# A change to a kernel

A Trainium2 kernel in raw Bass. Each change is traced through the code before it is run; then its result is given, and at the end why.

## The inputs

From the reference program:

~~~python
kernel_name = 'mk_recurrent_d1_jaxref_r8_870a1b'
~~~

The reference program's inputs, by name, type and shape:

~~~text
L0_attn_x: float32 [16, 256, 128]
L0_attn_w_q: float32 [128, 128]
L0_attn_w_k: float32 [8, 128]
L0_attn_w_v: float32 [8, 128]
L0_attn_w_out: float32 [128, 128]
L0_attn_softmax_scale: float32 [1]
L0_ffn_norm_scale: float32 [128]
L0_ffn_gate_w: float32 [128, 8]
L0_ffn_gate_b: float32 [8]
L0_ffn_mlp1_w: float32 [8, 128, 512]
L0_ffn_mlp1_b: float32 [8, 512]
L0_ffn_mlp2_w: float32 [8, 256, 128]
L0_ffn_mlp2_b: float32 [8, 128]
~~~

## The kernel

This version passes the check below. Parts that the changes do not touch are left out, as marked.

~~~python
from contextlib import ExitStack
import math
import numpy as np
import concourse.bass as bass
from concourse import mybir
from concourse.alu_op_type import AluOpType as ALU
ACT = mybir.ActivationFunctionType
F32 = mybir.dt.float32
BF16 = mybir.dt.bfloat16
I32 = mybir.dt.int32
AX = mybir.AxisListType.X
P = 128
B, S, D = 16, 256, 128
HEADS = 16
DK = D // HEADS
TOKENS = B * S
TILES = TOKENS // P
E, INNER, TOPK = 8, 256, 2
LIMIT, ALPHA, EPS = 7.0, 1.702, 1e-5
# ... lines 20 to 22 left out
HU = HEADS // 2
# ... lines 24 to 26 left out
KALL, KTOP = 96, 93
QS = 8
ROWS = 2 * P
# ... lines 30 to 38 left out
PADS = EB // PAD_TILES
CHUNKS = ((0, 2), (2, 2), (4, 4), (8, 4), (12, 4), (16, 4), (20, 4), (24, 4), (28, 4))
KEYS = ((0, 4), (4, 12), (16, 16))
# ... lines 42 to 55 stand in the diff
    return w + 4 if w + 4 < len(CHUNKS) else 0
def ring_items(w):
# ... lines 58 to 61 left out
    items = exps[0] + exps[1]
# ... lines 63 to 65 left out
    if c:
        items += [("xT", c)]
    items += exps[3]
    if c:
        items += [("q", c)]
    if w == RANK_AT:
# ... lines 72 to 77 stand in the diff
    items += exps[6]
    if c:
        items += [("kv", c)]
    if w == KEYS_AT:
        items += [("keys", 1), ("keys", 2)]
    if w in LATE_KEYS_AT:
# ... lines 84 to 91 left out
BEFORE_EXPERTS = len(FIRST_ITEMS) + sum(len(ring_items(w)) for w in range(EXPERTS_W))
RING = FIRST_ITEMS + [item for w in range(LAST_W + 1) for item in ring_items(w)]
RING_NO = {item: i for i, item in enumerate(RING)}
X_BANK = BEFORE_EXPERTS % 3
WIDE_FROM = len(FIRST_ITEMS) + sum(len(ring_items(w)) for w in range(UNITS))
WIDE_BANKS = (3, 4, 5, 6, WIDE_FROM % 3, (WIDE_FROM + 1) % 3, (WIDE_FROM + 2) % 3)
def ring_bank(item):
    i = RING_NO[item]
    return i % 3 if i < WIDE_FROM else WIDE_BANKS[(i - WIDE_FROM) % 7]
# ... lines 101 to 104 left out
def y_bank(v):
    return (X_BANK + 1 + (v + BLOCKS) % 2) % 3
def build(nc, x, wq, w24, wout, nscale, gate_b, w1, b1, w2, b2, scale, out):
    ctx = ExitStack()
    with ctx:
        def sb(name, shape, dt=F32):
            return ctx.enter_context(nc.sbuf_tensor(name, shape, dt))
# ... lines 112 to 118 stand in the diff
        rows = sb("rows", [P, TILES, TOPK, ROW])
        x_all = rows[:, :, :, :].rearrange("p t k c -> p (t k c)")[:, 0:TILES * D].rearrange("p (t d) -> p t d", d=D)
        s_b = sb("s_b", [P, 9, 2 * D])
# ... lines 122 to 131 stand in the diff
        ns_col = sb("ns_col", [P, 1])
        gb_row = sb("gb_row", [P, E])
        sc_col = sb("sc_col", [P, 1])
        ident = sb("ident", [P, P])
        ident_b = sb("ident_b", [P, P], BF16)
        before = sb("before", [P, P], BF16)
        ones_b = sb("ones_b", [P, P], BF16)
# ... lines 139 to 144 left out
        mv = sb("mv", [P, TILES, 2])
        lnb = sb("lnb", [P, 9, TILES])
        rstd, rms = lnb[:, 0, :], lnb[:, 1, :]
        kvg = sb("kvg", [P, TILES, 24])
        k_rows = key_mem[:, :].bitcast(BF16)[:, 0:TILES * KALL].rearrange("p (t c) -> p t c", c=KALL)
# ... lines 150 to 155 stand in the diff
        xnT = early[:, 0:1024].rearrange("p (a c) -> p a c", a=2)
        q_all = early[:, 1024:5120]
# ... lines 158 to 180 left out
        rs = sb("rs", [P, 10, TILES])
        rt = [w2_sb[:, i * TILES * E:(i + 1) * TILES * E] for i in range(8)]
# ... lines 183 to 199 left out
        st6 = scratch[:, 1640:1640 + TILES * 6].rearrange("p (t c) -> p t c", c=6)
        k_rest = scratch[:, 1840:1840 + 16 * DK].rearrange("p (t d) -> p t d", d=DK)
        ps = ctx.enter_context(nc.psum_tensor("ps", [P, 8, 512], F32))
# ... lines 203 to 209 stand in the diff
            xs_in0 xs_in1 xs_in2 xs_in3 xs_in4 xs_in5 xs_in6 xs_in7 xs_in8 xs_in9 xs_in10 xs_in11 w_st0 w_st1 w_st2 w_st3 w_st4 w_st5 w_st6 w_st7 xsT_ps xsT_sb h_ps glu_ok lin_ok top_ok hid_ok y_ps y_ok
            y_out0 y_out1 y_out2 y_out3 y_out4 y_out5 yb_in0 yb_in1 yb_in2 xr_in f1_ok f_ok th_ok gm_ok g_ok so_ok o_ok sd_ok od_ok out_done""".split()
        m = {n: sem(n) for n in names}
        x_in = [m[f"x_in{i}"] for i in range(6)]
        q_w = [m["q_w0"], m["q_w1"]]
# ... lines 215 to 220 left out
        N_WP, N_W = 4, 3
# ... lines 222 to 232 left out
        def keys_for(tile):
            return 1 + max(i for i, (a, n) in enumerate(KEY_BANKS) if a <= tile)
# ... lines 235 to 241 stand in the diff
                if w == EXPERTS_W:
                    for q in range(-1, BLOCKS + 2):
# ... lines 244 to 251 left out
        def _(sp):
            xv = x.rearrange("(t p) d -> p t d", p=P)
            for i, (a, n) in enumerate(((0, 2), (2, 2), (4, 4), (8, 8), (16, 8), (24, 8))):
                if i == 3:
# ... lines 256 to 262 stand in the diff
                sp.dma_start(dst, src).then_inc(m["w_in"], 16)
            def write_q(i):
                if i < 1:
                    sp.wait_ge(m["qd_ok"], 1)
                else:
                    sp.wait_ge(m["qp_ok"], 4 * i)
# ... lines 269 to 308 left out
            def load_weights(q):
                s = q % W_SLOTS
                if q == 0:
                    sp.wait_ge(m["route_ok"], 1)
                    sp.wait_ge(m["qp_ok"], 4 * (len(CHUNKS) - 1))
# ... lines 314 to 319 left out
                sp.dma_start(w1_st[:, s, :], w1[bass.ds(e, 1)].rearrange("a p c -> p (a c)")).then_inc(w_st[s], 16)
            def load_sorted(q):
# ... lines 322 to 326 left out
                if q == 8:
                    sp.wait_ge(m["b1_ps"], 1)
# ... lines 329 to 331 left out
            def first_rows():
                sp.wait_ge(m["scat"], 16 * TOPK * TILES)
# ... lines 334 to 347 left out
            def attend(u, w):
                if w == EXPERTS_W - 1:
# ... lines 350 to 360 stand in the diff
                if 2 <= w < 8:
# ... lines 362 to 376 stand in the diff
                if w in W1_AT:
                    load_weights(W1_AT.index(w))
                for b in range(B):
# ... lines 380 to 391 left out
            sp.wait_ge(m["out_done"], 16 * B)
        @block.gpsimd
        def _(pool):
            gp = nc.gpsimd
            count = [0]
            def link(ins):
                count[0] += 1
                ins.then_inc(m["pool_c"], 1)
                pool.wait_ge(m["pool_c"], count[0])
# ... lines 401 to 403 left out
            gp.tensor_copy(ident_b[:, :], ident[:, :]).then_inc(m["ident_ok"], 1)
            gp.memset(k_rows[:, :, KROWS:KTOP], 0.0)
            gp.memset(k_rows[:, :, KTOP:KALL], 1.0).then_inc(m["krow_in"], 1)
            link(gp.memset(v_all[:, :, :], 0.0))
            gp.memset(v_all[:, :, 16 + DK:16 + DK + 1], 1.0).then_inc(m["v_in"], 1)
            def constants():
# ... lines 410 to 418 left out
                gp.iota(rows[:, :, :, D].bitcast(I32), pattern=[[TOPK * P, TILES], [1, TOPK]], base=0,
                        channel_multiplier=TOPK)
                for i in range(8):
                    gp.memset(pow8[:, i:i + 1], float(8 ** i))
                gp.memset(nt[:, :, :], 0.0)
                gp.memset(scan[:, :, :], 0.0).then_inc(m["const_in"], 1)
# ... lines 425 to 431 stand in the diff
                qv = q_all[:, a * P:(a + n) * P]
                pool.wait_ge(m["q_sb"], i + 1)
                if i >= 2:
                    pool.wait_ge(q_w[r], q_writes(i - 2))
                gp.tensor_copy(q_parts[:, r, 0, 0:c], qv).then_inc(m["qp_ok"], 1)
                pool.wait_ge(m["qp_ok"], done + 1)
                gp.tensor_tensor(q_rest[:, r, 0:c], qv, q_parts[:, r, 0, 0:c], ALU.subtract).then_inc(m["qp_ok"], 1)
                pool.wait_ge(m["qp_ok"], done + 2)
                gp.tensor_copy(q_parts[:, r, 1, 0:c], q_rest[:, r, 0:c]).then_inc(m["qp_ok"], 1)
                pool.wait_ge(m["qp_ok"], done + 3)
                gp.tensor_tensor(q_parts[:, r, 2, 0:c], q_rest[:, r, 0:c], q_parts[:, r, 1, 0:c],
                                 ALU.subtract).then_inc(m["qp_ok"], 1)
            def places():
                pad, src = 16 * E, 0
                pool.wait_ge(m["rank_sb"], 2)
# ... lines 447 to 460 left out
                at = rs[:, 8:10, :].rearrange("p k t -> p (k t)")
                link(gp.tensor_tensor(at, two[:, :, 0], two[:, :, 1], ALU.add))
                gp.tensor_copy(pos_i[:, :, :], rs[:, 8:10, :].rearrange("p k t -> p t k")).then_inc(m["pos_ok"], 1)
                pool.wait_ge(m["pos_ok"], 1)
            def fill_row(t, k):
                gp.tensor_tensor(rows[:, t, k, 0:D], xn_all[:, t, :], rms[:, t:t + 1].to_broadcast([P, D]), ALU.mult
                                 ).then_inc(m["row_ok"], 1)
            def scatter(t, k):
                pool.wait_ge(m["row_ok"], TOPK * t + k + 1)
# ... lines 470 to 486 left out
            for q in range(BLOCKS):
# ... lines 488 to 490 left out
                at = xs_slot(q)[:, :, D:D + 1].bitcast(I32)
# ... lines 492 to 505 left out
            def gated(b):
                pool.wait_ge(m["g_ok"], b + 1)
                pool.wait_ge(m["s_ok"], b + 1)
                gp.tensor_tensor(tokens(xn_all, b), tokens(xn_all, b), s_slot(b), ALU.mult).then_inc(m["so_ok"], 1)
            def add_x(b):
                pool.wait_ge(m["so_ok"], b + 1)
# ... lines 512 to 517 stand in the diff
                    gated(i - 4)
                add_second(i)
                if i >= 4:
                    add_x(i - 4)
            for b in range(B - 4, POOL_OUT):
# ... lines 523 to 525 left out
        def _(act):
            sc = nc.scalar
# ... lines 528 to 533 left out
            def deviation(i):
                a, n = CHUNKS[i]
                act.wait_ge(m["var_ok"], i + 1)
                sc.activation(lnb[:, 3, a:a + n], lnb[:, 2, a:a + n], ACT.Sqrt).then_inc(m["std_ok"], 1)
            def late_roots():
                a = CHUNKS[LATE][0]
                act.wait_ge(m["ms_ok"], 1)
                sc.activation(lnb[:, 3, a:TILES], lnb[:, 2, a:TILES], ACT.Sqrt).then_inc(m["std_ok"], 1)
                sc.activation(lnb[:, 5, :], lnb[:, 4, :], ACT.Sqrt).then_inc(m["rms_ok"], 1)
# ... lines 543 to 548 left out
            def evac_xT(i):
# ... lines 550 to 554 left out
                sc.activation(xnT[:, i % 2, 0:n * P], ps[:, bank, 0:n * P], ACT.Copy).then_inc(m["xT_sb"], 1)
# ... lines 556 to 567 left out
            def evac_keys(i):
# ... lines 569 to 571 left out
                sc.activation(k_stack[0:KALL, a * P:(a + n) * P], ps[0:KALL, bank, :].bitcast(BF16)[:, 0:n * P],
                              ACT.Copy).then_inc(m["kst_sb"], 1)
# ... lines 574 to 607 left out
            def evac_ranks():
                bank = ring_bank(("rank", 0))
                act.wait_ge(m["rank_ps"], 1)
                at = 16 * E + E
                sc.activation(w2_sb[:, 0:512], ps[:, bank, :], ACT.Copy).then_inc(m["rank_sb"], 1)
                act.wait_ge(m["rank_sb"], 1)
                sc.activation(scan[:, 0, at:], w2_sb[:, 0:(TILES - 1) * E], ACT.Copy).then_inc(m["rank_sb"], 1)
            def evac_b1():
                bank = ring_bank(("b1", 0))
                act.wait_ge(m["b1_ps"], 1)
# ... lines 618 to 623 stand in the diff
                if b >= 2:
                    act.wait_ge(m_in[b % 2], 16 * (b // 2))
                sc.activation(m_T[:, b % 2, :], ps[0:6 * HU, bank, 0:S // 2].bitcast(BF16), ACT.Copy).then_inc(m["mT_sb"], 1)
            def evac_o(b):
# ... lines 628 to 630 left out
                sc.activation(o_T[:, :], pv_bank, ACT.Copy).then_inc(m["oT_sb"], 1)
            def evac_onT(b):
# ... lines 633 to 636 left out
                sc.activation(o_nT[:, :], ps[:, bank, 0:S], ACT.Copy).then_inc(m["onT_sb"], 1)
            def evac_s(b):
# ... lines 639 to 642 left out
                sc.activation(s_slot(b), ps[:, bank, 0:2 * D], ACT.Copy, scale=0.5).then_inc(m["s_ok"], 1)
# ... lines 644 to 651 left out
            def exps(u, first, end):
# ... lines 653 to 658 left out
                for k in range(first, end):
                    bank = ring_bank(("exp", CH * u + k))
                    act.wait_ge(m["exp_ps"], CH * u + k + 1)
                    sc.activation(probs[:, u % 2, k, :], ps[:, bank, :], ACT.Exp).then_inc(m["exp_ok"], 1)
            def attend(u, w):
# ... lines 664 to 681 left out
                    evac_q(c)
                if w == RANK_AT:
# ... lines 684 to 689 stand in the diff
                if turned:
                    evac_s((u - 3) // 2)
# ... lines 692 to 694 left out
                if w == KEYS_AT:
# ... lines 696 to 702 left out
                if w == RANK_AT - 1:
                    act.wait_ge(m["e_ok"], 1)
                    sc.activation(rs[:, 5, :], rs[:, 4, :], ACT.Exp).then_inc(m["e_exp"], 1)
# ... lines 706 to 708 left out
            def expert(q):
                if 0 <= q < BLOCKS:
                    if q == 0:
                        act.wait_ge(m["b1_sb"], 2)
                        act.wait_ge(m["pv_ok"], EXPERTS_AT - 1)
# ... lines 714 to 716 left out
                    for c in range(2):
                        for t, i in pieces(q):
                            at = slice(c * ROWS + t * P, c * ROWS + (t + 1) * P)
                            last = sc.activation(glu[:, q % 2, at], ps[:, h_bank(q), at], ACT.Silu, bias=b1_st[:, i, c:c + 1],
                                                 scale=ALPHA)
                        last.then_inc(m["glu_ok"], 1)
                if q == BLOCKS:
                    sc.activation(root1[:, :], ones_f[:, 0:1], ACT.Exp)
                if 0 <= q + 1 < BLOCKS:
# ... lines 726 to 732 left out
                    sc.activation(xT[:, r, :], ps[:, X_BANK, 0:ROWS], ACT.Copy, scale=ns_col[:, 0:1]).then_inc(m["xsT_sb"], 1)
# ... lines 734 to 736 left out
                if 0 <= v < BLOCKS:
# ... lines 738 to 740 left out
                    for t, i in pieces(v):
                        sc.activation(ys[:, v % Y_SLOTS, t, :], ps[:, y_bank(v), t * D:(t + 1) * D],
                                      ACT.Copy, scale=xs_slot(v)[:, t, D + 1:D + 2]).then_inc(m["y_ok"], 1)
            sequence(attend, expert)
        @block.tensor
        def _(pe):
            te = nc.tensor
            pe.wait_ge(m["ident_ok"], 1)
            def ring(item):
                i = RING_NO[item]
                j = i - WIDE_FROM
                if j >= 7:
                    pe.wait_ge(*released(i - 7))
                elif j >= 4:
                    pe.wait_ge(*released(WIDE_FROM - 3 + j - 4))
                elif j >= 0:
                    pe.wait_ge(m["max_ok"], 4 * UNITS)
                elif i >= 3:
                    pe.wait_ge(*released(i - 3))
                if i == BEFORE_EXPERTS:
                    pe.wait_ge(m["xsT_sb"], BLOCKS)
                elif i == BEFORE_EXPERTS + 1:
                    pe.wait_ge(m["y_ok"], 2 * BLOCKS - 2)
                elif i == BEFORE_EXPERTS + 2:
                    pe.wait_ge(m["y_ok"], PIECES)
                return ring_bank(item)
            def turn_keys(i):
                a, n = KEY_BANKS[i]
                bank = ring(("keys", i))
                pe.wait_ge(m["krow_ok"], (1, 2, 2, 3, 3)[i])
                for t in range(n):
                    last = te.transpose(ps[0:KALL, bank, :].bitcast(BF16)[:, t * P:(t + 1) * P],
                                        k_rows[:, a + t, 0:KALL], ident_b[:, :])
                last.then_inc(m["kst_ps"], 1)
            def turn_chunk(i):
# ... lines 776 to 781 left out
                for t in range(n):
                    last = te.transpose(ps[:, bank, t * P:(t + 1) * P], xn_all[:, a + t, :], ident[:, :])
                last.then_inc(m["xT_ps"], 1)
            def queries(i, h):
# ... lines 786 to 795 left out
                last = te.matmul(ps[:, bank, cols], wq_sb[:, :], xnT[:, i % 2, cols], start=True, stop=True)
                if h == 1 or i < 2:
                    last.then_inc(m["q_ps"], 1)
            def keys_values(i):
                n = CHUNKS[i][1]
                bank = ring(("kv", i))
                for t in range(n):
                    last = te.matmul(ps[:, bank, t * 24:(t + 1) * 24], xnT[:, i % 2, t * P:(t + 1) * P],
                                     w24_sb[:, :], start=True, stop=True)
                last.then_inc(m["kv_ps"], 1)
            def scores_exp(u, k):
# ... lines 807 to 814 left out
                at = b * S + tt * P
                te.matmul(ps[:, bank, :], k_stack[0:KALL, at:at + P], qs[0:KALL, u % QS, j * 512:(j + 1) * 512],
                          start=True, stop=True).then_inc(m["exp_ps"], 1)
            def scores_max(u, r):
# ... lines 819 to 821 left out
                if r == 0:
                    pe.wait_ge(qs_in[u % QS], 16 * (u // QS) + 16)
                    pe.wait_ge(m["kst_sb"], keys_for(2 * b + 1))
# ... lines 825 to 829 left out
                for i in range(4):
                    at = (4 * (r % 2) + i) * S + st * P
                    last = te.matmul(ps[:, 3 + 2 * (n % 2) + i // 2, (i % 2) * S:(i % 2 + 1) * S], qs[0:KTOP, u % QS, at:at + P],
                                     k_stack[0:KTOP, b * S:(b + 1) * S], start=True, stop=True)
                last.then_inc(m["max_ps"], 1)
            def values(u, tt):
# ... lines 836 to 841 left out
                for j in range(4):
                    last = te.matmul(pv_bank[32 * j:32 * j + 32, :], v_all[:, 2 * b + tt, 16 - 16 * c:48 - 16 * c],
                                     probs[:, u % 2, 4 * tt + j, :], start=(c == 0 and tt == 0), stop=(c == 1 and tt == 1))
                if tt == 1:
                    last.then_inc(m["pv_ok"], 1)
            def turn_m(b):
                bank = ring(("mT", b))
                pe.wait_ge(m["mpart"], 4 * b + 4)
                for st in range(2):
                    last = te.transpose(ps[0:6 * HU, bank, 0:S // 2].bitcast(BF16)[:, st * P:(st + 1) * P],
                                        m_parts[:, b % 2, st, :, :].rearrange("p i h -> p (i h)"), ident_b[:, :])
                last.then_inc(m["mT_ps"], 1)
            def ranks():
# ... lines 855 to 857 left out
                te.matmul(ps[:, bank, 0:256], ones_b[:, :], oh_b[:, :], start=True, stop=True)
                te.matmul(ps[:, bank, 256:512], before[:, :], oh_b[:, :], start=True, stop=True).then_inc(m["rank_ps"], 1)
            def bias_columns():
                bank = ring(("b1", 0))
                pe.wait_ge(m["hot_ok"], 1)
                pe.wait_ge(m["b1_in"], 16)
# ... lines 864 to 869 stand in the diff
                    for e in range(2):
                        last = te.transpose(pv_bank[:, (2 * st + e) * P:(2 * st + e + 1) * P],
                                            o_T[:, e * S + st * P:e * S + (st + 1) * P], ident[:, :])
                last.then_inc(m["oT_ps"], 1)
            def turn_on(b):
                bank = ring(("onT", b))
                pe.wait_ge(m["on_ok"], b + 1)
                for st in range(2):
                    last = te.transpose(ps[:, bank, st * P:(st + 1) * P],
                                        o_n[:, b % 2, 2 * st:2 * st + 2, :].rearrange("p e c -> p (e c)"), ident[:, :])
                last.then_inc(m["onT_ps"], 1)
            def project(b):
                bank = ring(("s", b))
                if b == 0:
                    pe.wait_ge(m["w_in"], 16 * N_W)
                pe.wait_ge(m["onT_sb"], b + 1)
                for st in range(2):
                    last = te.matmul(ps[:, bank, st * D:(st + 1) * D], o_nT[:, st * P:(st + 1) * P], wout_sb[:, :],
                                     start=True, stop=True)
                last.then_inc(m["s_ps"], 1)
# ... lines 890 to 908 left out
            def attend(u, w):
# ... lines 910 to 928 left out
                    queries(c, 1)
                if w == RANK_AT:
# ... lines 931 to 936 stand in the diff
                scores_exp(u, 5)
                if u == UNITS - 1:
# ... lines 939 to 954 left out
            def expert(q):
                if q == -1:
                    values(EXPERTS_AT - 1, 0)
                    pe.wait_ge(*released(BEFORE_EXPERTS - 3))
                elif q == 0:
                    values(EXPERTS_AT - 1, 1)
                    pe.wait_ge(m["max_ok"], 4 * EXPERTS_W)
# ... lines 962 to 969 stand in the diff
                if q >= 1 and q % 4 == 1 and q // 4 < WORDS:
                    words.append(packed_experts(pe, q // 4))
                if 0 <= q < BLOCKS:
# ... lines 973 to 979 left out
                    for h in range(2):
                        for c in range(2):
                            for t, i in pieces(q):
                                last = te.matmul(ps[:, h_bank(q) + h, c * ROWS + t * P:c * ROWS + (t + 1) * P],
                                                 w1_st[:, i % W_SLOTS, (2 * h + c) * P:(2 * h + c + 1) * P],
                                                 xT[:, r, t * P:(t + 1) * P], start=True, stop=True)
                        last.then_inc(m["h_ps"], 1)
                if 0 <= q + 1 < BLOCKS:
                    pe.wait_ge(xs_in[(q + 1) % X_SLOTS], 16 * ((q + 1) // X_SLOTS) + 16)
                    if q + 1 >= 1:
                        pe.wait_ge(m["xsT_sb"], q + 1)
                    for t, i in pieces(q + 1):
                        last = te.transpose(ps[:, X_BANK, t * P:(t + 1) * P], xs_slot(q + 1)[:, t, 0:D], ident[:, :])
                    last.then_inc(m["xsT_ps"], 1)
                v = q - 2
                if 0 <= v < BLOCKS:
                    pe.wait_ge(m["hid_ok"], v + 1)
                    if v >= 2:
                        pe.wait_ge(m["y_ok"], 2 * (v - 2) + 2)
                    bank = y_bank(v)
# ... lines 1000 to 1009 stand in the diff
        def _(dve):
            ve = nc.vector
            count = [0]
            def link(ins):
                count[0] += 1
                ins.then_inc(m["dve"], 1)
                dve.wait_ge(m["dve"], count[0])
            def statistics(i):
                a, n = CHUNKS[i]
                dve.wait_ge(x_in[x_dma(i)], 16)
                for t in range(a, a + n):
                    last = ve.bn_stats(st6[:, t, :], xn_all[:, t, :])
                last.then_inc(m["stat"], 1)
                dve.wait_ge(m["stat"], 2 * i + 1)
                for t in range(a, a + n):
                    last = ve.bn_aggr(mv[:, t, :], st6[:, t, :])
                last.then_inc(m["stat"], 1)
                dve.wait_ge(m["stat"], 2 * i + 2)
                ve.tensor_scalar(lnb[:, 2, a:a + n], mv[:, a:a + n, 1], EPS, None, ALU.add).then_inc(m["var_ok"], 1)
# ... lines 1029 to 1038 left out
            def norm(i):
                a, n = CHUNKS[i]
                dve.wait_ge(m["rstd_ok"], i + 1)
                for t in range(a, a + n):
                    ve.tensor_scalar(xn_all[:, t, :], xn_all[:, t, :], mv[:, t, 0:1], lnb[:, 0, t:t + 1],
                                     ALU.subtract, ALU.mult).then_inc(m["xn_ok"], 1)
            def split_q(i):
# ... lines 1046 to 1052 left out
                ve.tensor_tensor(q_parts[:, i % 2, 2, 0:c], q_rest[:, i % 2, 0:c], q_parts[:, i % 2, 1, 0:c],
                                 ALU.subtract).then_inc(m["qd_ok"], 1)
            def key_rows(h):
# ... lines 1056 to 1063 left out
                ve.tensor_copy(v_all[:, a:a + n, 16:16 + DK], kvg[:, a:a + n, E + DK:24]).then_inc(m["v_ok"], 1)
# ... lines 1065 to 1067 left out
                ve.tensor_tensor(part[2], replicated(rest, 3, 2), part[1], ALU.subtract).then_inc(m["krow_ok"], 1)
# ... lines 1069 to 1077 left out
            ve.tensor_scalar(w24_sb[:, 0:E], w24_sb[:, 0:E], ns_col[:, 0:1], None, ALU.mult).then_inc(m["w24_ok"], 1)
# ... lines 1079 to 1087 left out
            def moments():
                dve.wait_ge(m["var_ok"], len(CHUNKS))
                link(ve.reciprocal(lnb[:, 6, :], lnb[:, 2, :]))
                link(ve.tensor_tensor(lnb[:, 7, :], lnb[:, 6, :], mv[:, :, 1], ALU.mult))
                ve.tensor_scalar(lnb[:, 4, :], lnb[:, 7, :], EPS, None, ALU.add).then_inc(m["ms_ok"], 1)
            def late_inverses():
# ... lines 1094 to 1105 stand in the diff
            def t3(i):
                return rt[i].rearrange("p (t e) -> p t e", e=E)
            def over_e(col):
                return replicated(col, E, 2)
            def over_t(row):
                return replicated(row, TILES, 1)
            def best_two():
# ... lines 1113 to 1133 left out
                ve.tensor_tensor(rs[:, 4, :], rs[:, 2, :], rs[:, 0, :], ALU.subtract).then_inc(m["e_ok"], 1)
# ... lines 1135 to 1142 left out
                ve.tensor_tensor(oh_b[:, :], rt[4], rt[5], ALU.add).then_inc(m["oh_ok"], 1)
            def first_places():
                tot = rt[0].rearrange("p (t e) -> p e t", e=E)
                rank = rt[1].rearrange("p (t e) -> p t e", e=E)
                dve.wait_ge(m["const_in"], 1)
                dve.wait_ge(m["rank_sb"], 2)
# ... lines 1149 to 1161 left out
                ve.tensor_tensor(rank, rank, replicated(nt[:, 5, 8:16], TILES, 1), ALU.add).then_inc(m["base_ok"], 1)
            def shares():
                dve.wait_ge(m["e_exp"], 1)
                mark(ve.tensor_scalar(rs[:, 6, :], rs[:, 5, :], 1.0, None, ALU.add))
                yield
                mark(ve.reciprocal(rs[:, 7, :], rs[:, 6, :]))
# ... lines 1168 to 1173 stand in the diff
                ve.tensor_scalar(b1_hot, eid_f[0:E, 0:PIECES], e_col[0:E, 0:1], None, ALU.is_equal).then_inc(m["hot_ok"], 1)
            def block_experts():
                mark(ve.tensor_tensor(cmp_t[:, :, :], replicated(block_no[:, :], E, 2),
                                      replicated(nt[:, 3, 8:16], EB, 1), ALU.is_ge))
                yield
# ... lines 1179 to 1189 left out
            def route(part, times):
                for _ in range(times):
                    dve.wait_ge(m["dve"], count[0])
                    next(routing[part], None)
# ... lines 1194 to 1198 left out
            def normalise(b):
# ... lines 1200 to 1204 left out
                ve.tensor_tensor(o_n[:, r, :, :].rearrange("p i (j d) -> p i j d", j=8), ov[:, :, :, 0:DK],
                                 replicated(inv[:, r, :, :], DK, 3), ALU.mult).then_inc(m["on_ok"], 1)
            def split_m(b, stage):
# ... lines 1208 to 1216 left out
                elif stage == 1:
                    dve.wait_ge(m["mpart"], 4 * b + 1)
                    ve.tensor_tensor(part[1], all_neg, part[0], ALU.subtract).then_inc(m["mpart"], 1)
                    ve.tensor_tensor(rest, all_neg, part[0], ALU.subtract).then_inc(m["mpart"], 1)
                else:
                    dve.wait_ge(m["mpart"], 4 * b + 3)
                    ve.tensor_tensor(part[2], rest, part[1], ALU.subtract).then_inc(m["mpart"], 1)
            def reduce_max(u, r):
# ... lines 1225 to 1229 left out
                ve.tensor_reduce(neg[:, b % 2, st, h:h + 4],
                                 ps[:, 3 + 2 * (n % 2):5 + 2 * (n % 2), :].rearrange("p a (e t) -> p (a e) t", e=2),
                                 AX, ALU.max, negate=True).then_inc(m["max_ok"], 1)
            def gate(i):
# ... lines 1234 to 1239 stand in the diff
                xb = x_all[:, 2 * b:2 * b + 2, :].rearrange("p t d -> p (t d)")
                dve.wait_ge(m["g_ok"], b + 1)
                dve.wait_ge(m["s_ok"], b + 1)
                ve.tensor_tensor(g, g, s_slot(b), ALU.mult).then_inc(m["sd_ok"], 1)
                dve.wait_ge(m["sd_ok"], i + 1)
                dve.wait_ge(m["xr_in"], 128)
                ve.tensor_tensor(xb, xb, g, ALU.add).then_inc(m["od_ok"], 1)
            def attend(u, w):
                for r in range(4):
# ... lines 1249 to 1257 left out
                        moments()
                    if w == 1 and r == 3:
# ... lines 1260 to 1267 stand in the diff
                        normalise(u // 2 - 1)
                    if w == LATE_KEYS_AT[0] - 1 and r == 1:
                        key_rows(2)
                    if w == ROUTE_AT or w == ROUTE_AT + 1 and r < 2 or w == ROUTE_AT + 2 and r < 2:
                        route(0, 2)
                    if w == B1_AT - 1 and r == 1:
# ... lines 1274 to 1279 stand in the diff
                        route(2, 3)
                    if w == RANK_AT + 2 and r >= 1:
                        route(3, 2)
                for i in range(B):
# ... lines 1284 to 1289 left out
            def expert(q):
# ... lines 1291 to 1293 left out
                if q == 0:
                    dve.wait_ge(m["b1_sb"], 2)
                    dve.wait_ge(m["pv_ok"], EXPERTS_AT - 1)
# ... lines 1297 to 1302 left out
                for c in range(2):
                    for t, i in pieces(q):
                        at = slice(c * ROWS + t * P, c * ROWS + (t + 1) * P)
                        last = ve.tensor_scalar(lin[:, r, at], ps[:, h_bank(q) + 1, at], b1_st[:, i, 2 + c:3 + c], 1.0 + LIMIT,
                                                ALU.add, ALU.min)
                    last.then_inc(m["lin_ok"], 1)
                dve.wait_ge(m["glu_ok"], 2 * q + 2)
                ve.tensor_scalar(top[:, r, :], glu[:, r, :], GLU_TOP, 1.0 / ALPHA, ALU.min, ALU.mult).then_inc(m["top_ok"], 1)
                dve.wait_ge(m["top_ok"], q + 1)
                dve.wait_ge(m["lin_ok"], 2 * q + 2)
                if q >= HID:
                    dve.wait_ge(m["y_ps"], q - HID + 1)
                ve.scalar_tensor_tensor(hid[:, q % HID, :, :].rearrange("p c n -> p (c n)"), lin[:, r, :], 1.0 - LIMIT, top[:, r, :],
                                        ALU.max, ALU.mult).then_inc(m["hid_ok"], 1)
            sequence(attend, expert)
def kernel(L0_attn_x, L0_attn_w_q, L0_attn_w_k, L0_attn_w_v, L0_attn_w_out, L0_attn_softmax_scale,
           L0_ffn_norm_scale, L0_ffn_gate_w, L0_ffn_gate_b, L0_ffn_mlp1_w, L0_ffn_mlp1_b, L0_ffn_mlp2_w,
           L0_ffn_mlp2_b):
    import concourse.bacc as bacc
# ... lines 1322 to 1330 left out
    a["wout"] = np.ascontiguousarray(wo.reshape(D, D).T)
    a["nscale"] = np.ascontiguousarray(L0_ffn_norm_scale)
    a["gate_b"] = np.ascontiguousarray(L0_ffn_gate_b)
    w1 = np.asarray(L0_ffn_mlp1_w).reshape(E, D, INNER, 2)
    a["w1"] = np.ascontiguousarray(w1.transpose(0, 1, 3, 2).reshape(E, D, 2 * INNER))
# ... lines 1336 to 1342 stand in the diff
    args = [nc.dram_tensor(k, v.shape, mybir.dt.from_np(v.dtype), kind="ExternalInput").ap() for k, v in arrays.items()]
    out = nc.dram_tensor("out_0", (TOKENS, D), F32, kind="ExternalOutput").ap()
    build(nc, *args, out)
    res = run_bass_kernel_spmd(nc, [arrays], core_ids=[0])
    return res.results[0]["out_0"].reshape(B, S, D)
~~~

## The check

Each version is built for the chip and then run in the instruction-level simulator with its race detector on. The run must end, and the outputs must be finite and agree with the reference within bounds. A version can fail by a data race, a semaphore race, a deadlock, NaN or inf, wrong values, a read of memory that it has not written, or a refusal by the build. The simulator fills memory that was never written with NaN and refuses most reads of bytes that still belong to an earlier tile. The race detector takes semaphore waits and drains, with what follows from them, as order. Queue order serves between TensorE's matmuls and transposes, except in the row-tile case below; on another engine it does not order a compute instruction's write after an earlier compute instruction's read, whatever the distance. It also counts as data races, when nothing orders them, two engines on one PSUM bank and 32-partition quadrant, reads included; two matmuls from different row tiles of one tiling mode into one bank and quadrant; and two Pool instructions in which different Q7 cores both read or both write the same 16 partitions, the cores being counted from each operand's start partition. A wait on an engine's compute instruction covers its earlier compute instructions. Most reads of SBUF or PSUM bytes last written under another tensor's name are refused, padding included.

## Change 1, to the kernel above

~~~diff
--- before.py
+++ after.py
@@ -42,14 +42,14 @@
 KEY_BANKS = ((0, 4), (4, 8), (12, 4), (16, 8), (24, 8))
 EXPERTS_AT = 21
 LATE = 8
-KEYS_AT, LATE_KEYS_AT, ROUTE_AT, RANK_AT, BIAS_AT = 2, (12, 13), 5, 7, 13
-W1_AT, B1_AT = (15, 16, 17, 18, 19, 20, 21, 22), 16
+KEYS_AT, LATE_KEYS_AT, ROUTE_AT, RANK_AT, SHARE_AT = 2, (12, 13), 5, 7, 17
+W1_AT, B1_AT, B2_AT = (15, 16, 17, 18, 19, 20, 21, 22), 16, (18, 19, 20, 21, 22, 23, 24, 25)
 POOL_OUT = 14
 def replicated(ap, times, at):
     dims = [list(d) for d in ap.ap]
     return bass.AP(ap.tensor, ap.offset, dims[:at] + [[0, times]] + dims[at:])
 def tanh_step(i):
-    return EXPERTS_AT + 2 + (9 * i) // 16
+    return EXPERTS_AT + 3 + i // 2
 def unit_of(w):
     return max(w - 4, -1)
 def chunk_at(w):
@@ -72,6 +72,10 @@
         items += [("rank", 0)]
     if w == B1_AT:
         items += [("b1", 0)]
+    if w == SHARE_AT:
+        items += [("shares", 0)]
+    if w in B2_AT:
+        items += [("b2", B2_AT.index(w))]
     items += exps[4] + exps[5]
     if turned:
         items += [("s", (u - 3) // 2)]
@@ -112,7 +116,6 @@
         def sem(name):
             return ctx.enter_context(nc.semaphore(name))
         q_dram = nc.dram_tensor("q_dram", [B, 3, P, S], BF16, kind="Internal").ap()
-        bias_dram = nc.dram_tensor("bias_dram", [3, E * D], BF16, kind="Internal").ap()
         sorted_dram = nc.dram_tensor("sorted_dram", [EB * P, ROW], F32, kind="Internal").ap()
         y_dram = nc.dram_tensor("y_dram", [TOPK * TOKENS + PAD_TILES * P, D], F32, kind="Internal").ap()
         xn_all = sb("xn_all", [P, TILES, D])
@@ -122,10 +125,7 @@
         w2_sb = sb("w2_sb", [P, E * 2 * D])
         key_mem = sb("key_mem", [P, 3 * 2 * INNER])
         e_col = sb("e_col", [P, 1])
-        bias_rows = sb("bias_rows", [P, E * D], BF16)
-        bias_in = sb("bias_in", [P, E])
-        bias_rest = sb("bias_rest", [P, E])
-        bias_parts = sb("bias_parts", [P, 3, E], BF16)
+        b2_rows = sb("b2_rows", [P, 4 * D])
         wq_sb = sb("wq_sb", [P, D])
         wout_sb = sb("wout_sb", [P, D])
         w24_sb = sb("w24_sb", [P, 24])
@@ -150,6 +150,9 @@
         b1_st = key_mem[:, 0:PIECES * 4].rearrange("p (q c) -> p q c", c=4)
         b1_T = key_mem[0:E, 512:1024]
         b1_hot = key_mem[0:E, 1024:1024 + PIECES]
+        kvg_flat = kvg[:, :, :].rearrange("p t c -> p (t c)")
+        shares_T = kvg_flat[:, 240:496].rearrange("p (h c) -> p h c", h=2)
+        share_at = kvg_flat[:, 496:752]
         k_stack = sb("k_stack", [P, TOKENS], BF16)
         v_all = sb("v_all", [P, TILES, 48])
         early = sb("early", [P, 7680])
@@ -203,7 +206,7 @@
         pv_bank = ps[:, 7, :]
         names = """x_in0 x_in1 x_in2 x_in3 x_in4 x_in5 wp_in w_in w2_in w24_ok pad_in ident_ok krow_in v_in const_in pad_ok
             qz_in qa_in stat var_ok std_ok rstd_ok ms_ok rms_ok r_ok xn_ok xp_ok xT_ps xT_sb q_ps q_sb kv_ps kv_sb krow_ok kst_ps kst_sb v_ok
-            bias_ok b1_in hot_ok b1_ps b1_sb bias_w bias_r rows_ok dve qd_ok qp_ok q_w0 q_w1
+            b1_in hot_ok b1_ps b1_sb share_ok shT_ps shT_sb b2_ps b2_ok dve qd_ok qp_ok q_w0 q_w1
             qs_in0 qs_in1 qs_in2 qs_in3 qs_in4 qs_in5 qs_in6 qs_in7 nb_ok yb_in3 yb_in4 yb_in5 yb_in6 yb_in7 yb_in8
             max_ps max_ok mpart mT_ps mT_sb m_in0 m_in1 exp_ps exp_ok pv_ok oT_sb oT_ps inv_ok on_ok onT_ps onT_sb s_ps s_ok
             oh_ok rank_ps rank_sb e_ok e_exp base_ok pos_ok p_ok route_ok pool_c row_ok scat
@@ -235,7 +238,8 @@
         def released(i):
             kind, n = RING[i]
             return {"exp": (m["exp_ok"], n + 1), "mT": (m["mT_sb"], n + 1), "onT": (m["onT_sb"], n + 1),
-                    "s": (m["s_ok"], n + 1), "keys": (m["kst_sb"], n + 1), "rank": (m["rank_sb"], 1), "b1": (m["b1_sb"], 2),
+                    "s": (m["s_ok"], n + 1), "keys": (m["kst_sb"], n + 1), "rank": (m["rank_sb"], 1), "b1": (m["b1_sb"], 2), "shares": (m["shT_sb"], 1),
+                    "b2": (m["b2_ok"], n + 1),
                     "xT": (m["xT_sb"], n + 1), "q": (m["q_sb"], n + 1), "kv": (m["kv_sb"], n + 1)}[kind]
         def sequence(attend, expert):
             for w in range(LAST_W + 1):
@@ -256,7 +260,7 @@
                     sp.wait_ge(m["wp_in"], 16 * N_WP)
                 sp.dma_start(xn_all[:, a:a + n, :], xv[:, a:a + n, :]).then_inc(x_in[i], 16)
             for dst, src in (
-                (bias_in[:, :], b2.rearrange("(p c) -> p c", p=P)),
+                (b2_rows[:, :], b2),
                 (gb_row[:, :], gate_b.rearrange("(a d) -> a d", a=1).to_broadcast([P, E])),
                 (wout_sb[:, :], wout),
             ):
@@ -350,11 +354,11 @@
                     first_rows()
                 if 1 <= u and u + 7 < UNITS:
                     load_q(u + 7)
-                if u == EXPERTS_AT + 1:
+                if u == EXPERTS_AT + 2:
                     for r in range(Y_SLOTS):
                         sp.wait_ge(y_out[r], 16 * sum(len(pieces(q)) for q in range(r, BLOCKS, Y_SLOTS)))
                 for i in range(B):
-                    if EXPERTS_AT + max(1, i // 2) == u:
+                    if EXPERTS_AT + max(2, i // 2) == u:
                         load_y(i)
                 if w % 2 == 0 and 2 <= w <= UNITS:
                     load_m(w // 2 - 1)
@@ -362,15 +366,10 @@
                     write_q(w + 1)
                 if 2 <= w < 2 + PADS:
                     fill_pads(w - 2)
-                if w == BIAS_AT + 2:
-                    sp.wait_ge(m["bias_ok"], 1)
-                    sp.dma_start(bias_dram.rearrange("i (p c) -> p i c", p=P), bias_parts[:, :, :]).then_inc(m["bias_w"], 16)
-                    sp.wait_ge(m["bias_w"], 16)
-                    sp.wait_ge(m["rows_ok"], 1)
-                    sp.dma_start(bias_rows[0:3, :], bias_dram).then_inc(m["bias_r"], 16)
                 if w == 14:
                     sp.wait_ge(m["pos_ok"], 1)
                     sp.wait_ge(m["route_ok"], 1)
+                    sp.wait_ge(m["share_ok"], 1)
                     sp.dma_start(w2_sb[:, :], w2).then_inc(m["w2_in"], 16)
                     sp.wait_ge(m["kst_ps"], len(KEY_BANKS))
                     sp.dma_start(b1_T, b1).then_inc(m["b1_in"], 16)
@@ -425,7 +424,6 @@
                 link(gp.memset(pad_row[:, :, :], 0.0))
                 gp.iota(pad_row[:, :, D:D + 1].bitcast(I32).rearrange("p t a -> p (t a)"), pattern=[[1, PAD_TILES]],
                         base=TOPK * TOKENS, channel_multiplier=PAD_TILES).then_inc(m["pad_ok"], 1)
-                gp.memset(bias_rows[:, :].bitcast(F32), 0.0).then_inc(m["rows_ok"], 1)
             def split_q(i):
                 a, n = CHUNKS[i]
                 r, done, c = i % 2, 4 * (i - 1), n * P
@@ -512,6 +510,7 @@
                 pool.wait_ge(m["xr_in"], 128)
                 gp.tensor_tensor(tokens(x_all, b), tokens(x_all, b), tokens(xn_all, b), ALU.add).then_inc(m["o_ok"], 1)
             pool.wait_ge(m["row_ok"], TOPK * TILES)
+            pool.wait_ge(m["b2_ok"], len(B2_AT))
             for i in range(B):
                 add_first(i)
                 if i >= 4:
@@ -618,6 +617,11 @@
                 halves_of = ps[:, bank, 0:4 * PIECES].rearrange("p (c q) -> p q c", c=4)
                 sc.activation(b1_st[:, :, 0:2], halves_of[:, :, 0:2], ACT.Copy, scale=ALPHA).then_inc(m["b1_sb"], 1)
                 sc.activation(b1_st[:, :, 2:4], halves_of[:, :, 2:4], ACT.Identity, bias=ones_f[:, 0:1]).then_inc(m["b1_sb"], 1)
+            def evac_shares():
+                bank = ring_bank(("shares", 0))
+                act.wait_ge(m["shT_ps"], 1)
+                sc.activation(shares_T[:, :, :], ps[:, bank, 0:2 * P].rearrange("p (h c) -> p h c", h=2), ACT.Copy
+                              ).then_inc(m["shT_sb"], 1)
             def evac_mT(b):
                 bank = ring_bank(("mT", b))
                 act.wait_ge(m["mT_ps"], b + 1)
@@ -684,6 +688,8 @@
                     evac_ranks()
                 if w == B1_AT:
                     evac_b1()
+                if w == SHARE_AT:
+                    evac_shares()
                 exps(u, 4, 6)
                 if w == 2:
                     late_roots()
@@ -864,6 +870,18 @@
                 for c in range(4):
                     last = te.matmul(ps[:, bank, c * PIECES:(c + 1) * PIECES], b1_T[:, c * P:(c + 1) * P], b1_hot, start=True, stop=True)
                 last.then_inc(m["b1_ps"], 1)
+            def turn_shares():
+                bank = ring(("shares", 0))
+                pe.wait_ge(m["share_ok"], 1)
+                for h in range(2):
+                    last = te.transpose(ps[:, bank, h * P:(h + 1) * P], share_at[:, h * P:(h + 1) * P], ident[:, :])
+                last.then_inc(m["shT_ps"], 1)
+            def bias_of(k):
+                bank = ring(("b2", k))
+                at = slice(32 * (k % 4), 32 * (k % 4) + 32)
+                pe.wait_ge(m["shT_sb"], 1)
+                pe.wait_ge(m["w_in"], 16 * N_W)
+                te.matmul(ps[:, bank, :], shares_T[at, k // 4, :], b2_rows[at, :], start=True, stop=True).then_inc(m["b2_ps"], 1)
             def turn_o(b):
                 pe.wait_ge(m["oT_sb"], b + 1)
                 for st in range(2):
@@ -931,6 +949,10 @@
                     ranks()
                 if w == B1_AT:
                     bias_columns()
+                if w == SHARE_AT:
+                    turn_shares()
+                if w in B2_AT:
+                    bias_of(B2_AT.index(w))
                 scores_exp(u, 4)
                 if u >= 2 and u % 2 == 0:
                     turn_o(u // 2 - 1)
@@ -962,8 +984,6 @@
                 elif q == 2:
                     for i in range(BEFORE_EXPERTS - 2, BEFORE_EXPERTS):
                         pe.wait_ge(*released(i))
-                    pe.wait_ge(m["bias_r"], 16)
-                    pe.wait_ge(m["rows_ok"], 1)
                     pe.wait_ge(m["w2_in"], 16)
                 elif q == BLOCKS + 1:
                     begin(EXPERTS_AT, EXPERTS_W)
@@ -1000,10 +1020,9 @@
                     for t, i in pieces(v):
                         e = expert_of(pe, words, i)
                         yt = ps[:, bank, t * D:(t + 1) * D]
-                        te.matmul(yt, ones_b[:, :], bias_rows[:, bass.ds(e * D, D)], start=True, stop=False)
                         for c in range(2):
                             last = te.matmul(yt, hid[:, v % HID, c, t * P:(t + 1) * P],
-                                             w2_sb[:, bass.ds(e * 2 * D + c * D, D)], start=False, stop=(c == 1))
+                                             w2_sb[:, bass.ds(e * 2 * D + c * D, D)], start=(c == 0), stop=(c == 1))
                     last.then_inc(m["y_ps"], 1)
             sequence(attend, expert)
         @block.vector
@@ -1094,12 +1113,6 @@
                 root(LATE)
                 dve.wait_ge(m["rms_ok"], 1)
                 ve.reciprocal(rms, lnb[:, 5, :]).then_inc(m["r_ok"], 1)
-            def biases():
-                dve.wait_ge(m["w_in"], 16 * N_W)
-                link(ve.tensor_copy(bias_parts[:, 0, :], bias_in[:, :]))
-                link(ve.tensor_tensor(bias_rest[:, :], bias_in[:, :], bias_parts[:, 0, :], ALU.subtract))
-                link(ve.tensor_copy(bias_parts[:, 1, :], bias_rest[:, :]))
-                ve.tensor_tensor(bias_parts[:, 2, :], bias_rest[:, :], bias_parts[:, 1, :], ALU.subtract).then_inc(m["bias_ok"], 1)
             def mark(ins):
                 count[0] += 1
                 ins.then_inc(m["dve"], 1)
@@ -1168,6 +1181,13 @@
                 yield
                 ve.tensor_copy(rows[:, :, 0, D + 1], rs[:, 7, :]).then_inc(m["p_ok"], 1)
                 ve.tensor_tensor(rows[:, :, 1, D + 1], rs[:, 7, :], rs[:, 5, :], ALU.mult).then_inc(m["p_ok"], 1)
+                mark(ve.tensor_tensor(rs[:, 6, :], rs[:, 7, :], rs[:, 5, :], ALU.mult))
+                yield
+                mark(ve.tensor_tensor(t3(2), t3(4), over_e(rs[:, 7, :]), ALU.mult))
+                yield
+                mark(ve.tensor_tensor(share_at.rearrange("p (t e) -> p t e", e=E), t3(5), over_e(rs[:, 6, :]), ALU.mult))
+                yield
+                ve.tensor_tensor(share_at, share_at, rt[2], ALU.add).then_inc(m["share_ok"], 1)
             def one_hot():
                 dve.wait_ge(m["route_ok"], 1)
                 dve.wait_ge(m["kst_ps"], len(KEY_BANKS))
@@ -1234,6 +1254,11 @@
                 f = xn_all[:, 2 * i:2 * i + 2, :].rearrange("p t d -> p (t d)")
                 dve.wait_ge(m["th_ok"], i + 1)
                 ve.scalar_tensor_tensor(f, th[:, i % 3, :], 1.0, f, ALU.add, ALU.mult).then_inc(m["g_ok"], 1)
+            def add_bias(k):
+                dve.wait_ge(m["b2_ps"], k + 1)
+                dve.wait_ge(m["row_ok"], TOPK * 4 * (k + 1))
+                x4 = xn_all[:, 4 * k:4 * k + 4, :].rearrange("p t d -> p (t d)")
+                ve.tensor_tensor(x4, x4, ps[:, ring_bank(("b2", k)), :], ALU.add).then_inc(m["b2_ok"], 1)
             def out_tail(b):
                 i = b - POOL_OUT
                 g = xn_all[:, 2 * b:2 * b + 2, :].rearrange("p t d -> p (t d)")
@@ -1260,8 +1285,6 @@
                         key_rows(1)
                     if w == 3 and r == 0:
                         late_inverses()
-                    if w == BIAS_AT and r == 0:
-                        biases()
                     if r == 2 and u % 2 == 0 and u >= 2:
                         invert(u // 2 - 1)
                     if r == 3 and u % 2 == 0 and u >= 2:
@@ -1274,6 +1297,10 @@
                         one_hot()
                     if w == RANK_AT and r == 2:
                         route(1, 3)
+                    if w == LATE_KEYS_AT[0] and r < 3:
+                        route(1, 1)
+                    if w in B2_AT and r == 2:
+                        add_bias(B2_AT.index(w))
                     if w == RANK_AT and r == 3:
                         route(2, 6)
                     if w == RANK_AT + 1 and r == 0:
@@ -1336,7 +1363,10 @@
     a["b1"] = np.ascontiguousarray(np.asarray(L0_ffn_mlp1_b).reshape(E, 2, P, 2).transpose(0, 3, 1, 2).reshape(E, 2 * INNER))
     w2 = np.asarray(L0_ffn_mlp2_w).reshape(E, 2, P, D)
     a["w2"] = np.ascontiguousarray(w2.transpose(2, 0, 1, 3).reshape(P, E * 2 * D))
-    a["b2"] = np.ascontiguousarray(L0_ffn_mlp2_b).reshape(-1)
+    a["b2"] = np.zeros((4, 4, E, 4, D), np.float32)
+    for t in range(4):
+        a["b2"][:, t, :, t, :] = np.asarray(L0_ffn_mlp2_b)
+    a["b2"] = a["b2"].reshape(P, 4 * D)
     a["scale"] = np.ascontiguousarray(L0_attn_softmax_scale)
     nc = bacc.Bacc("TRN2", target_bir_lowering=False, num_devices=1)
     arrays = {f"in_{k}": v for k, v in a.items()}
~~~

### Trace

1. The diff in order.
- Constants: BIAS_AT goes; SHARE_AT=17 and B2_AT=18..25 arrive; `tanh_step` starts at unit 24.
- `ring_items` gains ("shares",0) and ("b2",0..7).
- `bias_dram`, `bias_rows`, `bias_in`, `bias_rest` and `bias_parts` go; `b2_rows` [128,512] fp32 arrives.
- `shares_T` and `share_at` alias `kvg` columns 240:496 and 496:752.
- Semaphores: four go, five arrive. `released` gains two kinds.
- SP: new `b2` load; y loads start at unit 23; bias DMAs go; the w2 load also waits `share_ok`.
- Pool: the memset and `rows_ok` go; a wait for `b2_ok` 8 arrives.
- ACT: `evac_shares`. PE: `turn_shares`, `bias_of`, no ones matmul.
- DVE: `biases` goes, `shares` grows, `add_bias` arrives, with three extra route calls.
- Host: `b2` becomes block-diagonal.

2. Shapes and values. `share_at` column is 8t+e, 256 columns. Half h transposes tiles 16h..16h+15 onto partitions 8(t%16)+e. For k=0, partitions 0:32 of half 0 hold tiles 0..3; k=5 takes partitions 32:64 of half 1, tiles 20..23; k=7 takes 96:128 of half 1, tiles 28..31. The host array (4,4,E,4,D) reshapes to row 32g+8t+e, column 128t+d, nonzero only where the two t agree. Output [128,512] is four tiles of bias, matching `x4`. The old value was share·(hW+b2) by the ACT scale; the new one is share·hW plus share·b2. Weights are rs7 for `t3(4)` and rs7·rs5 for `t3(5)`, the same pair written to `rows`. Values agree where `add_first` accumulates onto `xn_all`; its body is left out.

3. Does the `shares` generator advance as counted? `route(1, 3)` in window 7 runs the add, then the reciprocal, then both `p_ok` writes plus the new rs6 product. rs6 was last read by the reciprocal, and `route` waits `dve` before each `next`. Window 12 with r=0,1,2 runs the `t3(2)` product, the `share_at` product, then the add with `share_ok`. Each read of a previous result follows a mark and a wait. All steps run.

4. Could `share_at` overwrite live `kvg`? Columns 496:752 are tiles 20..31, read by `key_rows(2)` in window 11, r=1. DVE order alone does not cover a write after a read. At window 12, r=1 `route` waits the mark put on the r=0 product, issued after those reads; a wait on an engine's compute instruction covers its earlier compute instructions. Ordered. `shares_T` is written by ACT after `shT_ps`, which follows `share_ok`, after the same reads. Column 752 is within 768.

5. `rt[2]` is `w2_sb` 512:768, outside the 0:512 that `evac_ranks` writes. Earlier DVE uses lie before marks that are waited. Whether Pool's `places` touches `rt[2]`, or overwrites `rt[4]` or `rt[5]`, stands in left-out lines; nothing printed shows it. The w2 DMA that overwrites all of it now waits `pos_ok`, `route_ok` and `share_ok`, the last from window 12, so window 14 does not stick.

6. Ring order. PE issues queries, ranks, b1, shares, b2, then `scores_exp(u,4)`; the list places shares and b2 before exps[4]. ACT puts `evac_shares` before `exps(u, 4, 6)`. With b2 at index i, its bank was released by item i-3, and item i+3 waits `b2_ok` n+1. So DVE's PSUM read has no neighbour in its bank, and the Trainium skill's rule to guard by bank is met.

7. Row tiles. `bias_of` uses 32-row tiles at 0, 32, 64, 96; queue order does not serve across them. Two b2 outputs in one bank, or a b2 and an earlier full-array output, are separated by the `released` waits, so the order is by semaphore. Start partitions 0/32/64/96 are legal positions in the Trainium skill's TensorE page. Output is 512 fp32, one bank.

8. Can PE and DVE stick? Item i+3 comes after exp 4 and exp 5. DVE reaches `add_bias` at r=2, after `invert`, whose `turn_o` PE issues between exp 4 and exp 5, before the blocking item. The placement of `scores_max` r=2 is left out. `row_ok` targets are 8, 40 for k=4, and 64 for k=7, of 64 fills, which precede Pool's final additions.

9. Experts. b2 0..6 lie in windows 18..24; b2 7 lies in window 25, after the expert loop, on PE and DVE alike. `X_BANK`, `y_bank` and `WIDE_BANKS` derive from the list, so added items shift them consistently. Pool's `b2_ok` 8 comes at unit 21. The first tanh is at unit 24, the first y load at 23, so nothing before unit 21 needs Pool's additions. Last tanh: 24+7=31, as the old 23+8. For i=15 the load is at unit 28. Closed.

10. `xn_all` hazards in `add_bias`. Its write follows PE's transposes through `b2_ps` (a later PE instruction) and Pool's fills through `row_ok` 8(k+1), covering tiles up to 4k+3 at both k. Pool reads the result only after `b2_ok` 8. The DVE instruction has one PSUM input and one SBUF input, both fp32. Legal.

11. Removed waits. PE's `bias_r` and `rows_ok` guarded only `bias_rows` as far as printed. `w_in` still counts three loads, 48, and `bias_of` waits it before reading `b2_rows`. DVE's removed `w_in` wait came at window 13, after the gate work at window 5, so that work did not lean on it.

12. Expert accumulation. `start=(c == 0)` clears the bank's bits, but the previous piece's group is already complete and its data stays. Both matmuls of a group are adjacent. The `y_ok` waits are unchanged.

13. Space: 2048+32+32+48 bytes go and 2048 arrive, so usage falls. One semaphore net is added.

14. Forecast: no fault follows from the printed lines. The riskiest new access is the DVE write of `share_at` over `kvg`, closed by `dve.wait_ge(m["dve"], count[0])` at window 12, r=1; the residual doubt is `rt[2]` against Pool's hidden `places`. A pass is expected.

Verdict before the run: it passes the check (chance of passing: 80 in 100).

### Result

The version passed the check. It also gave the right result on a Trainium2 chip.

## Why change 1 passed

A near version failed with a data race:

~~~text
PsumBankConflict: PSUM bank conflict (core 0): Activation READ(ps) and the earlier PE WRITE(ps) both use PSUM bank 2, partitions 0-31, and nothing orders them: the earlier instruction is PE instruction #989 and engine Activation is only synchronized with PE instructions through #988.
Prior Instruction I-5158 :  PE Matmult wait:S[w_in]>=48 out=[dt.float32@ps_set+1280:[[4096, 128], [1, 256]]] in=[dt.float32@b2_rows_set:[[512, 32], [1, 256]], dt.float32@kvg_set+240:[[768, 32], [1, 128]]] start_tensor_calc=True stop_tensor_calc=True tile_size=(32, 128) tile_position=(0, 0)  update:S[b2_ps]++1
[cut]
~~~

From that version to this one (the hunks that bear on the fault; 6 others are left out):

~~~diff
--- before.py
+++ after.py
@@ -75,4 +75,6 @@
     if w == SHARE_AT:
         items += [("shares", 0)]
+    if w in B2_AT:
+        items += [("b2", B2_AT.index(w))]
     items += exps[4] + exps[5]
     if turned:
@@ -238,4 +240,5 @@
             return {"exp": (m["exp_ok"], n + 1), "mT": (m["mT_sb"], n + 1), "onT": (m["onT_sb"], n + 1),
                     "s": (m["s_ok"], n + 1), "keys": (m["kst_sb"], n + 1), "rank": (m["rank_sb"], 1), "b1": (m["b1_sb"], 2), "shares": (m["shT_sb"], 1),
+                    "b2": (m["b2_ok"], n + 1),
                     "xT": (m["xT_sb"], n + 1), "q": (m["q_sb"], n + 1), "kv": (m["kv_sb"], n + 1)}[kind]
         def sequence(attend, expert):
@@ -876,13 +878,9 @@
                 last.then_inc(m["shT_ps"], 1)
             def bias_of(k):
-                t = 2 * k
-                g, h, c = (t % 16) // 4, t // 16, (t % 4) // 2
-                if k == 0:
-                    pe.wait_ge(m["shT_sb"], 1)
-                    pe.wait_ge(m["w_in"], 16 * N_W)
-                else:
-                    pe.wait_ge(m["b2_ok"], k)
-                te.matmul(ps[:, X_BANK, ROWS:2 * ROWS], shares_T[32 * g:32 * g + 32, h, :],
-                          b2_rows[32 * g:32 * g + 32, c * 2 * D:(c + 1) * 2 * D], start=True, stop=True).then_inc(m["b2_ps"], 1)
+                bank = ring(("b2", k))
+                at = slice(32 * (k % 4), 32 * (k % 4) + 32)
+                pe.wait_ge(m["shT_sb"], 1)
+                pe.wait_ge(m["w_in"], 16 * N_W)
+                te.matmul(ps[:, bank, :], shares_T[at, k // 4, :], b2_rows[at, :], start=True, stop=True).then_inc(m["b2_ps"], 1)
             def turn_o(b):
                 pe.wait_ge(m["oT_sb"], b + 1)
@@ -954,4 +952,6 @@
                 if w == SHARE_AT:
                     turn_shares()
+                if w in B2_AT:
+                    bias_of(B2_AT.index(w))
                 scores_exp(u, 4)
                 if u >= 2 and u % 2 == 0:
@@ -1013,6 +1013,4 @@
                     last.then_inc(m["xsT_ps"], 1)
                 v = q - 2
-                if 0 <= v < B:
-                    bias_of(v)
                 if 0 <= v < BLOCKS:
                     pe.wait_ge(m["hid_ok"], v + 1)
~~~

The easiest place to break was PSUM banking of the bias product. `bias_of` takes `bank = ring(("b2", k))`, so PE first waits on `released(i - 3)`, the evacuation of that bank's previous item. Afterwards `"b2": (m["b2_ok"], n + 1)` makes PE item i+3 wait until DVE's `add_bias` has read the bank.

The near version wrote `ps[:, X_BANK, ROWS:2 * ROWS]` from `expert`. It issued `bias_of(v)` directly after the transposes into `ps[:, X_BANK, ...]` and their `xsT_ps` increment. ACT's likely partner is the copy `sc.activation(xT[:, r, :], ps[:, X_BANK, 0:ROWS], ...)`. The message's offset 1280 is bank 2, column 256, so X_BANK was 2 there, and ACT was synchronized only through PE #988 while the matmul was #989. The `w_in` wait on that matmul marks it as k=0. Disjoint columns give no protection: the message and the Trainium skill's PSUM page both go by bank and 32-partition quadrant, reads included.

The passing version moves the product into `attend`, windows 18 to 25, with its own ring item.

The trace in hindsight. The forecast was right. Step 6 decided it: release of item i-3 before the matmul, `b2_ok` before item i+3. Recounted: `row_ok` 8, 40, 64; last tanh unit 31; first y load 23; 2160 bytes go and 2048 arrive on the bias buffers. Step 14 named the `kvg` overwrite as riskiest; the near run broke in the bank sharing that step 6 had closed. Steps 5, 8 and 11 leaned on left-out lines: Pool's `places` against `rt[2]`, the place of `scores_max`, and the gate's wait for its inputs. The pass settles these for the simulator, without showing which lines order them; the chip run shows right values only.

To carry over. When a new matmul output is placed in a PSUM bank, check that every other engine's read of that bank and quadrant, in any columns, is ordered before or after it by a wait, and that the bank's next writer waits for the new reader.
